# A change to a kernel

A Trainium2 kernel in raw Bass. Each change is traced through the code before it is run; then its result is given, and at the end why.

## The inputs

The reference program's inputs, by name, type and shape:

~~~text
x: float32 [4, 512, 288]
cond_1152: float32 [4, 288]
L0_cond_P: float32 [288, 64]
L0_cond_W: float32 [2016, 288]
L0_cond_b: float32 [2016]
L1_cond_W_qkv: float32 [288, 864]
L1_cond_b_qkv: float32 [864]
L1_cond_W_proj: float32 [288, 288]
L1_cond_b_proj: float32 [288]
L1_cond_W_fc1: float32 [288, 1152]
L1_cond_b_fc1: float32 [1152]
L1_cond_W_fc2: float32 [1152, 288]
L1_cond_b_fc2: float32 [288]
L1_cond_W_ada: float32 [288, 1728]
L1_cond_b_ada: float32 [1728]
L2_cond_w_qkv: float32 [288, 864]
L2_cond_b_qkv: float32 [864]
L2_cond_w_proj: float32 [288, 288]
L2_cond_b_proj: float32 [288]
L2_cond_qn_g: float32 [18]
L2_cond_qn_b: float32 [18]
L2_cond_kn_g: float32 [18]
L2_cond_kn_b: float32 [18]
L2_cond_w1: float32 [288, 1152]
L2_cond_b1: float32 [1152]
L2_cond_w2: float32 [1152, 288]
L2_cond_b2: float32 [288]
L2_cond_w_ada: float32 [288, 1728]
L2_cond_b_ada: float32 [1728]
L3_cond_w_adaln: float32 [288, 1728]
L3_cond_b_adaln: float32 [1728]
L3_cond_w_qkv: float32 [288, 864]
L3_cond_b_qkv: float32 [864]
L3_cond_w_proj: float32 [288, 288]
L3_cond_b_proj: float32 [288]
L3_cond_w_gate: float32 [288, 4]
L3_cond_w1: float32 [4, 288, 1152]
L3_cond_b1: float32 [4, 1152]
L3_cond_w2: float32 [4, 1152, 288]
L3_cond_b2: float32 [4, 288]
~~~

## The kernel

This version passes the check below. Parts that the changes do not touch are left out, as marked.

~~~python
from contextlib import ExitStack
import numpy as np
import concourse.bass as bass
from concourse import mybir
F32 = mybir.dt.float32
F32R = mybir.dt.float32r
ALU = mybir.AluOpType
ACT = mybir.ActivationFunctionType
AX = mybir.AxisListType.X
B, N, C = 4, 512, 288
H, HD = 16, 18
FF = 4 * C
D = 64
LAYERS = 3
EXPERTS = (1, 1, 4)
TT = N // 128
FT = FF // 128
# ... lines 18 to 30 left out
EBASE = [sum(EXPERTS[:l]) for l in range(LAYERS + 1)]
# ... lines 32 to 34 left out
def ticks():
    seq = [("p", 0, i, 0) for i in range(PTICKS)]
    starts_a, starts_m = [], []
    for l in range(LAYERS):
# ... lines 39 to 46 left out
for _l in range(LAYERS):
    PIECES += [("w1", _l, 0, c) for c in range(3)] + [("w2", _l, 0, c) for c in range(3)]
    if _l + 1 < LAYERS:
        PIECES += [("wq", _l + 1, 0, c) for c in range(3)]
for _e in range(1, EXPERTS[-1]):
    PIECES += [("w1", LAYERS - 1, _e, c) for c in range(3)] + [("w2", LAYERS - 1, _e, c) for c in range(3)]
# ... lines 53 to 56 left out
def attention_window(l, b):
    y, z, y2 = b + 1, b - 1, b + 2
    out = [(0, "agate", l, b, 0)]
# ... lines 60 to 65 left out
    proj = (6, 8, 10, 16) if l != 1 else (7, 13, 16, 19)
    if z >= 0:
        out += [(proj[t], "proj", l, z, t) for t in range(TT)]
    if y < B:
        out += [(t, "place", l, y, g) for g, t in enumerate((8, 16, 26 if l == 1 else 24, 32))]
        if l != 1:
            out += [(t, "qk", l, y, j) for j, t in enumerate((2, 4, 12, 19, 26))]
            out += [(t, "v", l, y, k) for k, t in enumerate((14, 21, 22, 24))]
        else:
            for k, t in enumerate((0, 2, 3, 5)):
                out += [(t, "tok", l, y, TT + k), (t + 2, "var", l, y, TT + k)]
            out += [(7, "root", l, y, 1), (9, "inverse", l, y, 1)]
            out += [(t, "qk", l, y, j) for j, t in enumerate((4, 6, 12, 23, 28))]
            out += [(t, "v", l, y, k) for k, t in enumerate((10, 11, 14, 15))]
    if y2 < B:
        out += [(4 + t, "stats1", l, y2, t) for t in range(TT)]
        out += [(12 if l == 1 else 20, "mean1", l, y2, 0)]
        out += [(t, "ln1", l, y2, c) for c, t in enumerate((18, 20, 21) if l == 1 else (27, 28, 30))]
        if l == 1:
            for k, t in enumerate((24, 26, 27, 29)):
                out += [(t, "tok", l, y2, k), (t + 2, "var", l, y2, k)]
            out += [(31, "root", l, y2, 0), (33, "inverse", l, y2, 0)]
    if b == 0:
        out += [(2, "wp", l, 0, 0)] if l > 0 else []
    if b == 1:
        out += [(2, "mlpc", l, 0, 0)]
    if b == B - 1:
        out += [(2 + t, "stats2", l, 0, t) for t in range(TT)] + [(12, "mean2", l, 0, 0)]
        out += [(t, "ln2", l, 0, c) for c, t in enumerate((19, 21, 23))]
        first = PIECE["w1", l, 0, 0]
        out += [(t, "load", l, first + q, 0) for q, t in enumerate((0, 0, 5, 9, 13, 17))]
        out += [(4 + 4 * q, "split", l, first + q, 0) for q in range(6)]
        if l + 1 < LAYERS:
            out += [(t, "load", l, PIECE["wq", l + 1, 0, 0] + q, 0) for q, t in enumerate((21, 26))]
        else:
            out += [(10, "wg", l, 0, 0)]
    return out
def leaving(l):
    out = [(2, "out", l, STEPS - 1, 0), (4, "turn", l, STEPS - 1, 0)]
    out += [(6 + 2 * t, "proj", l, B - 1, t) for t in range(TT)] + [(15, "b2", l, 0, 0)]
    out += [(t // 2, "stats2", l, 1, t) for t in range(TT)] + [(2, "mean2", l, 1, 0)]
    return out + [(t, "ln2", l, 1, c) for c, t in enumerate((9, 11, 13))]
def dense_window(l, v):
    n = l + 1
    out = [(4, "fin", l, v - 1, 0)] if v > 0 else []
    if v == 0:
        out += leaving(l)
        out += [(8, "load", l, PIECE["wq", n, 0, 2], 0)]
        for c in range(3):
            out += [(4 + 5 * c, "centre", n, c, 0)] if n == 1 else []
            out += [(5 + 5 * c, "split", n, PIECE["wq", n, 0, c], 0)]
        out += [(17, "bias", n, 0, 0)]
    if v == 1:
        out += [(0, "ones", n, 0, 0)]
        out += [(t // 2, "stats2", l, 2, t) for t in range(TT)] + [(2, "mean2", l, 2, 0)]
        out += [(t, "ln2", l, 2, c) for c, t in enumerate((7, 9, 11))]
        out += [(10 + t // 2, "stats1", n, 0, t) for t in range(TT)] + [(12, "mean1", n, 0, 0)]
        out += [(t, "ln1", n, 0, c) for c, t in enumerate((17, 19, 21))]
    if v == 2:
        out += [(0, "vones", n, 0, 0)]
        out += [(t // 2, "stats2", l, 3, t) for t in range(TT)] + [(3, "mean2", l, 3, 0)]
        if n != 1:
            out += [(t, "ln2", l, 3, c) for c, t in enumerate((8, 10, 12))]
            out += [(t, "qk", n, 0, j) for j, t in enumerate((5, 7, 9, 13, 15))]
            out += [(t, "place", n, 0, g) for g, t in enumerate((9, 11))]
            out += [(16, "v", n, 0, 0), (17, "v", n, 0, 1)]
            out += [(14 + w, "warm", n, w, 0) for w in range(4)]
        else:
            out += [(t, "ln2", l, 3, c) for c, t in enumerate((10, 12, 14))]
            for k, t in enumerate((5, 6, 7, 8, 9, 11, 13, 15)):
                out += [(t, "tok", n, 0, k), (t + 2, "var", n, 0, k)]
            out += [(10, "root", n, 0, 0), (12, "inverse", n, 0, 0), (17, "root", n, 0, 1), (19, "inverse", n, 0, 1)]
            out += [(16, "qk", n, 0, 0), (17, "qk", n, 0, 1)]
            out += [(t, "place", n, 0, g) for g, t in enumerate((20, 25))]
    if v == 3:
        if n != 1:
            out += [(0, "v", n, 0, 2), (1, "v", n, 0, 3)]
            out += [(w - 4, "warm", n, w, 0) for w in range(4, 16)]
            out += [(6, "max", n, 0, 0)]
            out += [(5 + t // 2, "stats1", n, 1, t) for t in range(TT)] + [(7, "mean1", n, 1, 0)]
            out += [(t, "ln1", n, 1, c) for c, t in enumerate((12, 14, 16))]
        else:
            out += [(t, "v", n, 0, t) for t in range(TT)]
            out += [(t, "qk", n, 0, j) for j, t in ((2, 5), (3, 7), (4, 8))]
            out += [(3 + w, "warm", n, w, 0) for w in range(16)]
            out += [(13, "max", n, 0, 0)]
            out += [(3 + t // 2, "stats1", n, 1, t) for t in range(TT)] + [(5, "mean1", n, 1, 0)]
            out += [(t, "ln1", n, 1, c) for c, t in enumerate((10, 11, 12))]
            for k, t in enumerate((15, 16, 17, 18)):
                out += [(t, "tok", n, 1, k), (t + 2, "var", n, 1, k)]
            out += [(20, "root", n, 1, 0), (22, "inverse", n, 1, 0)]
        out += [(21, "fin", l, 3, 0)]
        out += [(18, "place", n, 0, 2), (18, "place", n, 0, 3)]
    return out
def expert_window(l, v):
    e, b = divmod(v, B)
    out = [(4, "fin", l, v - 1, 0)] if v > 0 else []
    if v == 0:
        out += leaving(l)
    if e == 0:
        out += [(3, "gate", l, b, 0), (5, "gexp", l, b, 0), (7, "weigh", l, b, 0)]
        if 0 < b < B - 1:
            out += [(5 + t // 2, "stats2", l, b + 1, t) for t in range(TT)] + [(7, "mean2", l, b + 1, 0)]
            out += [(t, "ln2", l, b + 1, c) for c, t in enumerate((12, 14, 16))]
    if e + 1 < EXPERTS[l]:
        first = PIECE["w1", l, e + 1, 0]
        if b > 0:
            for q, t in enumerate((6, 12)):
                n = first + 2 * (b - 1) + q
                out += [(t - 6, "load", l, n, 0), (t, "split", l, n, 0)]
    if v == EXPERTS[l] * B - 1:
        out += [(21, "fin", l, v, 0)]
    return out
def opening():
    out = [(0, "ones", 0, 0, 0), (0, "vones", 0, 0, 0)]
    out += [(2 + g, "onerow", 0, 0, g) for g in range(4)]
    for b, (t, u) in enumerate(((0, 1), (2, 3), (6, 7), (9, 10))):
        out += [(t, "ym", 0, b, 0), (u, "l0", 0, b, 0)]
# ... lines 184 to 193 stand in the diff
    out += [(t, "warm", 0, w, 0) for w, t in enumerate((15, 15, 16, 17, 18, 19, 20, 21, 24, 25, 26, 27, 28, 29, 30, 31))]
    out += [(t, "ln1", 0, 1, c) for c, t in enumerate((26, 28, 30))]
    return out + [(23, "max", 0, 0, 0)]
def items():
    out = [(t, *key) for t, *key in opening()]
    for l in range(LAYERS):
        for b in range(B):
            out += [(AT[l] + 32 * b + t, *key) for t, *key in attention_window(l, b)]
        for v in range(B * EXPERTS[l]):
            rows = dense_window(l, v) if EXPERTS[l] == 1 else expert_window(l, v)
            out += [(MT[l] + 2 * FT * v + t, *key) for t, *key in rows]
    out += [(t + 3, "scale", l, b, 1 + (kind == "mean2")) for t, kind, l, b, k in out if kind in ("mean1", "mean2")]
    return sorted(out, key=lambda x: x[0])
ITEMS = items()
ON_BANK = ("ln1", "ln2", "qk", "tok", "v", "max", "proj", "gate")
def number(kinds):
    return {tuple(key): n for n, key in enumerate(key for t, *key in ITEMS if key[0] in kinds)}
MISC = number(ON_BANK)
HELD = number(("ln1", "ln2", "qk"))
HELD_KEYS = list(HELD)
NORM = number(("mean1", "mean2"))
NORM_KEYS = list(NORM)
QKS = number(("qk",))
# ... lines 217 to 224 stand in the diff
    if s >= 2:
        return 3 + (16 * (s - 2) + i) % 3
    if l == 0 and s == 0:
        return (5, 6, 0, 1, 2)[i % 5]
    return 5 + i % 2
def row_room(l, s, i):
    k = 16 * s + i
# ... lines 232 to 244 stand in the diff
    for t, *key in ITEMS:
        if key[0] in LAG[engine]:
            out[min(t + LAG[engine][key[0]], len(TICKS) - 1)].append(tuple(key))
    return out
def query_unit(i):
    return i // 8, 1 - i % 2, i % 8 // 2
def key_unit(u):
    return u % 4 // 2, u % 2, u // 4
def build(nc, a, out):
    with ExitStack() as ctx:
        start = nc.sbuf_base + (-nc.sbuf_base) % 32
        def at(offset, name, shape, dt=F32):
            return nc.alloc_sbuf_tensor_at(name, shape, dt, offset=start + offset)
        ps = ctx.enter_context(nc.psum_tensor("ps", [128, 8, 512], F32))
        sk_rows = nc.dram_tensor("sk_rows", (B, SKP), F32)
        gate_rows = nc.dram_tensor("gate_rows", (LAYERS, B, 2, C), F32).ap()
        heads_t = nc.dram_tensor("heads_t", (B, 2 * H, 2, HD, N), F32).ap()
        o_w1, o_w2, o_qk, o_stage, o_wq, o_v, o_hq, o_ot, o_pr, o_raw, o_wp, o_rest = (
            0, 23040, 43776, 76544, 84736, 102016, 112256, 122496, 134784, 151168, 161408, 166016)
        W1 = [at(o_w1, "W1a", [128, 5, FF], F32R), at(o_qk, "W1b", [128, 5, FF], F32R)]
        W2 = [at(o_w2, "W2a", [128, 2, FT, C], F32R), at(o_qk + 23040, "W2b", [128, 2, FT, C], F32R)]
        QK = at(o_qk, "QK", [128, 4, 2, 2, N], F32R)
        stage = at(o_stage, "stage", [126, 2, 2, N], F32R)
        WQ = at(o_wq, "WQ", [128, 5, 3 * C], F32R)
        V = at(o_v, "V", [128, 2, TT, 320])
        HQ = at(o_hq, "HQ", [128, 5, N], F32R)
        HQ0 = at(o_ot, "HQ0", [128, 5, N], F32R)
        oT = at(o_ot, "oT", [128, 5, N])
        oTok = at(o_ot + 10240, "oTok", [128, 16, 32])
        Pr = at(o_pr, "Pr", [128, 2, 4, N])
        G = at(o_pr, "G", [128, 3, 2, N], F32R)
        g32 = at(o_pr + 12288, "g32", [128, 2, N])
# ... lines 277 to 297 left out
        ada = rest("ada", [128, LAYERS, 3, 4, B])
# ... lines 299 to 308 left out
        agate = rest("agate", [128, 2, C])
# ... lines 310 to 340 left out
        arow = at(o_w1 + 20736, "arow", [B, 2, C])
# ... lines 342 to 379 left out
        ada_in = [sem(f"ada_in{l}") for l in range(LAYERS)]
# ... lines 381 to 493 left out
        def target(kind, l, i):
            return hq(i) if kind == "ln1" else hm(l, i)
        def hq_over(l, b):
            ends = [("v", l, b, TT - 1), ("tok", l, b, 2 * TT - 1) if l == 1 else ("qk", l, b, QT - 1)]
            return max(MISC[k] for k in ends) + 1
        def proj_over(l, b):
            return MISC["proj", l, b, TT - 1] + 1
# ... lines 501 to 517 left out
        def _(sp):
# ... lines 519 to 527 left out
            for l in range(LAYERS):
# ... lines 529 to 531 left out
                return src.broadcast_to([128, C])
            def load_piece(n):
                kind, l, e, c = PIECES[n]
                if n >= 2:
                    sp.wait_ge(raw_lo, n - 1)
                if kind == "w1" and l == 1 and c == 0:
                    sp.wait_ge(misc_full, MISC["qk", 1, B - 1, QT - 1] + 1)
                dst, landed = raw[:, n % 2, :], raw_in[n % 2]
                if kind == "w2":
                    k = 3 * c
                    sp.dma_start(dst[:, 0:3 * C].rearrange("p (t c) -> p t c", c=C),
                                 a[f"w2_{l}"][e, 128 * k:128 * (k + 3), :].rearrange("(t p) c -> p t c", p=128)).then_inc(landed, 16)
                    return
                src, cols = (a["w_qkv"][l], 3 * C) if kind == "wq" else (a[f"w1_{l}"][e], FF)
                if c < 2:
                    sp.dma_start(dst[:, 0:cols], src[128 * c:128 * c + 128, :]).then_inc(landed, 16)
                    return
                for r in range(3):
                    sp.dma_start(dst[32 * r:32 * r + 32, 0:cols], src[256:C, :]).then_inc(landed, 16)
                if kind == "wq":
                    sp.dma_start(dst[BROW:BROW + 2, 0:cols], a["b_qkv"][l:l + 1, :].broadcast_to([2, cols])).then_inc(landed, 16)
            load_piece(0)
            load_piece(1)
            sp.dma_start(WP[:, :, :], a["w_proj"][0]).then_inc(wp_in, 16)
            sp.dma_start(qkcol[:, :, :], a["qkcol"]).then_inc(col_in, 16)
            sp.wait_ge(skew_ev, 4)
            sp.dma_start(sk_rows.ap(), skrow[:, :]).then_inc(skew_out, 16)
            sp.wait_ge(skew_out, 16)
            sp.dma_start(Up[0:32, :, :], bass.AP(sk_rows, 0, [[62, 32], [SKP, B], [1, D]])).then_inc(skew_in, 16)
            sp.wait_ge(consts, 9)
            sp.dma_start(Up[32:64, :, 32:64], bass.AP(sk_rows, 64, [[62, 32], [SKP, B], [1, 32]])).then_inc(skew_in, 16)
            load_piece(2)
            def gate_row(l, v):
# ... lines 565 to 572 stand in the diff
                key = ("qk", l, b, j)
                sp.wait_ge(low_done, HELD[key] + 1)
                z, n = QKS[key] % 2, QROWS[j] // HD
                for part in range(2):
                    sp.dma_start(heads_t[b, 7 * j:7 * j + n, part],
                                 stage[0:QROWS[j], z, part, :].bitcast(F32)).then_inc(heads_out[j], 16)
            def place(l, b, g):
                for j in range(8 * g // 7, (8 * g + 7) // 7 + 1):
                    sp.wait_ge(heads_out[j], 32 * (B * l + b + 1))
                if b > 0:
                    sp.wait_ge(b_full, 16 * (STEPS * l + 4 * (b - 1) + g + 1))
                elif l > 0:
                    sp.wait_ge(b_full, 16 * STEPS * l)
                    if g >= 2:
                        sp.wait_ge(f_full, FT * B * EBASE[l])
                for qk in range(2):
                    for half in range(2):
                        h, r = 8 * g + 4 * qk + 2 * half, HALF * half
                        both, single = (0, QR2) if qk == 0 else (QR1, 0)
                        sp.dma_start(QK[r + both:r + both + 2 * HD, g, qk, :, :].bitcast(F32),
                                     heads_t[b, h:h + 2].rearrange("h p d n -> (p d) h n")).then_inc(qk_in[g], 16)
                        sp.dma_start(QK[r + single:r + single + HD, g, qk, :, :].bitcast(F32),
                                     heads_t[b, h:h + 2, 0].rearrange("h d n -> d h n")).then_inc(qk_in[g], 16)
                if b == 0 and l > 0:
                    one_rows(g)
            def one_rows(g):
                sp.wait_ge(ones_set, 1)
                for half in range(2):
                    row = HALF * half + QROW
                    sp.dma_start(QK[row:row + 1, g, 1, :, :].bitcast(F32),
                                 HQ[BROW:BROW + 1, 4, :].bitcast(F32).unsqueeze(1).broadcast_to([1, 2, N])).then_inc(qk_in[g], 16)
            def place_max(l, s):
# ... lines 605 to 610 left out
            def load_rows(kind, l, b):
                if kind == "wp":
                    sp.wait_ge(acc_free, TT * B * EBASE[l])
                    sp.dma_start(WP[:, :, :], a["w_proj"][l]).then_inc(wp_in, 16)
                elif kind == "agate":
                    n = B * l + b
                    if n == 0:
                        sp.wait_ge(l0_done, B * TT)
                    sp.wait_ge(gate_out, 16 * (2 * l + 1))
                    if n >= 2:
                        sp.wait_ge(misc_free, proj_over(*divmod(n - 2, B)))
                    sp.dma_start(agate[:, n % 2, :], wide(gate_rows[l, b, 0:1, :])).then_inc(agate_in[n % 2], 16)
                elif kind == "mlpc":
                    sp.wait_ge(gate_out, 16 * (2 * l + 2))
                    if l > 0:
                        sp.wait_ge(fin_done, B * l)
                    sp.dma_start(b1col[:, 0:EXPERTS[l], :], a[f"b1_{l}"]).then_inc(mlp_in, 16)
                    for b in range(B):
                        sp.dma_start(gbc[:, b, :], wide(gate_rows[l, b, 1:2, :])).then_inc(mlp_in, 16)
                    if EXPERTS[l] > 1:
                        sp.dma_start(rawg[:, 0:2, :], a["w_gate"][0:256, :].rearrange("(s p) n -> p s n", p=128)).then_inc(mlp_in, 16)
                        for r in range(3):
                            sp.dma_start(rawg[32 * r:32 * r + 32, 2, :], a["w_gate"][256:C, :]).then_inc(mlp_in, 16)
                else:
                    sp.wait_ge(misc_full, proj_over(l, B - 1))
                    for e in range(EXPERTS[l]):
                        sp.dma_start(b2row[:, e, :], wide(a[f"b2_{l}"][e:e + 1])).then_inc(b2_in, 16)
            for todo in agenda("SP"):
                for kind, l, i, k in todo:
                    if kind == "qk":
                        spill(l, i, k)
                    elif kind == "place":
                        place(l, i, k)
                    elif kind == "max":
                        place_max(l, i)
                    elif kind == "load":
# ... lines 647 to 655 stand in the diff
                sp.wait_ge(out_ready, TT * (b + 1))
                sp.dma_start(out[b].rearrange("(t p) c -> p t c", p=128), X[:, TT * b:TT * b + TT, :]).then_inc(out_done, 16)
            sp.wait_ge(out_done, 16 * B)
        @block.gpsimd
        def _(pool):
            pool.memset(ident[:, :], 0.0).then_inc(pool_done, 1)
            pool.memset(below[:, :], 0.0).then_inc(pool_done, 1)
            pool.memset(mask[:, :], 0.0).then_inc(pool_done, 1)
            pool_steps[0] = 3
            pool.wait_ge(pool_done, 3)
            pool.affine_select(out=ident[:, :], in_=ident[:, :], compare_op=ALU.not_equal, fill=1.0,
                               base=0, pattern=[[-1, 128]], channel_multiplier=1).then_inc(consts, 1)
            pool.affine_select(out=below[:, :], in_=below[:, :], compare_op=ALU.is_ge, fill=-1.0,
                               base=0, pattern=[[1, D]], channel_multiplier=-1).then_inc(consts, 1)
            pool.memset(neghalf[:, :], -0.5).then_inc(consts, 1)
            pool.memset(halves[:, 0:1], 0.5).then_inc(consts, 1)
            pool.memset(halves[:, 1:2], -0.5).then_inc(consts, 1)
            pool.affine_select(out=mask[:, :], in_=mask[:, :], compare_op=ALU.is_ge, fill=1.0,
                               base=0, pattern=[[-1, D]], channel_multiplier=1).then_inc(pool_done, 1)
            pool.wait_ge(pool_done, pool_step())
            pool.wait_ge(consts, 5)
            pool.tensor_copy(mask[32:64, 32:64], below[32:64, 32:64]).then_inc(consts, 1)
            pool.wait_ge(consts, 6)
            pool.memset(mask[32:64, 0:32], 0.0).then_inc(consts, 1)
            pool.wait_ge(consts, 7)
            pool.memset(Up[:, :, :], 0.0).then_inc(consts, 1)
            pool.wait_ge(consts, 8)
            pool.tensor_tensor(ident2[:, :], ident[0:D, 0:D], ident[0:D, 0:D], ALU.add).then_inc(consts, 1)
            pool.wait_ge(consts, 9)
            def add_unit(r):
                unit = (ident[0:D, 0:D] if r < DEGREE - 1 else ident2[:, :]).unsqueeze(1).broadcast_to([D, B, D])
                for x in range(2):
# ... lines 688 to 700 left out
            for j in range(D):
                root_pair(j)
                for slot, kind, *args in BACKGROUND:
                    if kind == "split" and slot == j:
# ... lines 705 to 726 left out
            def work(kind, l, i, k):
# ... lines 728 to 743 left out
                elif kind in ("ln1", "ln2", "qk"):
                    h = HELD[key]
                    pool.wait_ge(misc_free, MISC[key] + 1)
                    if kind == "qk":
# ... lines 748 to 760 left out
                elif kind == "proj":
# ... lines 762 to 765 left out
                elif kind == "tok":
# ... lines 767 to 773 left out
                elif kind == "root":
# ... lines 775 to 788 left out
                elif kind == "split":
                    low_weights(i)
                elif kind == "wg":
# ... lines 792 to 811 left out
        def _(dve):
# ... lines 813 to 909 left out
            def finish(l, v):
# ... lines 911 to 913 left out
                dve.wait_ge(fin_done, min(U, B * EBASE[LAYERS - 1])) if U > 0 else None
# ... lines 915 to 932 left out
            def choose(l, b):
                n = MISC["gate", l, b, 0]
# ... lines 935 to 983 left out
            def work(kind, l, i, k):
                key = (kind, l, i, k)
                if kind == "l0":
# ... lines 987 to 1033 left out
                elif kind == "proj":
# ... lines 1035 to 1040 left out
                    dve.tensor_tensor(ptmp[:, p % 2, :], ps[:, 7, 0:C], agate[:, n % 2, :], ALU.mult).then_inc(misc_free, 1)
                elif kind == "var":
                    n = TOK["tok", l, i, k]
# ... lines 1044 to 1048 left out
                elif kind == "root":
# ... lines 1050 to 1059 left out
                elif kind == "inverse":
                    n = ROOT["root", l, i, k]
# ... lines 1062 to 1072 left out
                elif kind == "warm":
# ... lines 1074 to 1077 left out
                elif kind == "gate":
# ... lines 1079 to 1098 left out
        def _(act):
            def high_weights(n):
# ... lines 1101 to 1109 left out
                elif kind != "wq" and e == 1:
                    act.wait_ge(b_full, 16 * STEPS * LAYERS)
# ... lines 1112 to 1120 left out
            act.activation(cexp[:, :, :], ccol[:, :, :], ACT.Exp, scale=-1.0).then_inc(silu_exp, 1)
            def gram_copy(j):
# ... lines 1123 to 1125 left out
                act.activation(RG[:, j % 2, j:D], ps[0:D, 2 + j % 2, j:D], ACT.Copy, scale=4.0).then_inc(g_copied, 1)
            def gram_scale(j):
# ... lines 1128 to 1131 left out
                act.activation(RG2[:, j % 2, j + 1:D], RG[:, j % 2, j + 1:D], ACT.Copy, scale=roots[:, j, 1:2]).then_inc(g_scaled, 1)
# ... lines 1133 to 1135 left out
            def skew_spread():
                act.wait_ge(skew_sum, 1)
                sc = 2.0 ** -SQUARINGS
                for i, x in enumerate((sc, -sc)):
                    act.activation(EX[:, 0, i], Up[:, :, :], ACT.Copy, scale=x / DEGREE).then_inc(exp_ev, 1)
                for i, x in enumerate((sc, -sc)):
                    act.activation(BB[:, i], Up[:, :, :], ACT.Copy, scale=x).then_inc(skew_done, 1)
# ... lines 1143 to 1152 left out
            def exp_copy(r):
                k = 1.0 / (DEGREE - 1 - r) if r < DEGREE - 1 else 1.0
                for x in range(2):
                    act.wait_ge(exp_mm, 2 * r + x + 1)
                    act.activation(EX[:, (r + 1) % 2, x].rearrange("p b j -> p (b j)"), ps[0:D, 6 + x, 0:B * D],
                                   ACT.Copy, scale=k).then_inc(exp_ev, 1)
            def row_copy(l, v, bank):
                n = AROW["arow", l, v, 0]
                act.wait_ge(arow_mm, n + 1)
                if n >= 2:
                    last = [key for key, m in AROW.items() if m == n - 2][0]
                    if last in AGATE:
                        act.wait_ge(gate_out, 16 * (AGATE.index(last) + 1))
                    else:
                        act.wait_ge(acol_mm, ACOL[last] + 1)
                act.activation(arow[:, n % 2, :], ps[0:B, bank, 0:C], ACT.Copy).then_inc(arow_ev, 1)
            def column_copy(l, v, bank):
                n = ACOL["arow", l, v, 0]
                act.wait_ge(acol_mm, n + 1)
                q = (0, 1, 3, 4).index(v)
                act.activation(ada[:, l, 0:2, q, :], ps[:, bank, C:C + 2 * B].rearrange("p (c b) -> p c b", b=B), ACT.Copy)
                act.activation(ada[0:96, l, 2, q, :], ps[0:96, bank, C + 2 * B:C + 3 * B], ACT.Copy).then_inc(acol_ev, 1)
            background = dict(x=xt_copy, y=y_copy, exp=exp_copy, skew=skew_copy, turn=lambda: skew_spread(),
                              high=high_weights, bias=bias_row, arow=row_copy, acol=column_copy)
# ... lines 1177 to 1195 left out
            def scale_rows(key):
# ... lines 1197 to 1201 left out
                for t in range(TT):
                    act.activation(xn[:, t, 0:C], X[:, TT * b + t, :], ACT.Identity, bias=shift[:, t:t + 1],
                                   scale=rstd[:, t:t + 1]).then_inc(xn_part, 1)
                act.wait_ge(xn_part, TT * (i + 1))
                act.activation(xn[:, :, C:C + 64].rearrange("p t (r c) -> p t r c", r=2),
                               xn[:, :, C - 32:C].unsqueeze(2).broadcast_to([128, TT, 2, 32]), ACT.Copy).then_inc(xn_ready, 1)
            def room(kind, l, b):
                if kind == "ln1":
                    if b == 0 and l > 0:
                        act.wait_ge(misc_full, proj_over(l - 1, B - 1))
                    elif b == 1 and l > 0:
                        act.wait_ge(f_full, FT * (B * EBASE[l - 1] + 3))
                    elif b > 1:
                        act.wait_ge(misc_full, hq_over(l, b - 1))
                elif b == 0:
                    act.wait_ge(misc_full, hq_over(l, B - 1))
                elif b == 1:
                    act.wait_ge(av_done, 4 * STEPS * (l + 1))
                elif EXPERTS[l] == 1:
                    if b == 2:
                        act.wait_ge(f_full, FT * (B * EBASE[l] + 1))
                    else:
                        act.wait_ge(b_full, 16 * STEPS * (l + 1))
                elif b == 2:
                    act.wait_ge(misc_full, proj_over(l, B - 1))
                else:
                    act.wait_ge(misc_full, hq_over(l, B - 1))
            def work(kind, l, i, k):
                key = (kind, l, i, k)
                if kind == "ym":
                    act.wait_ge(ym_mm, i + 1)
                    if i >= 2:
# ... lines 1234 to 1245 stand in the diff
                if kind == "bias":
                    bias_row(l)
                    return
                if kind == "scale":
                    scale_rows(("mean1" if k == 1 else "mean2", l, i, 0))
                    return
                if kind == "root":
                    act.wait_ge(var_set, ROOT[key] + 1)
                    act.activation(qroot[:, 1, :, :], qvar[:, ROOT[key] % 2, :, :], ACT.Sqrt).then_inc(root_set, 1)
                    return
                if kind == "wg":
                    act.wait_ge(mlp_in, mlp_in_total(l))
                    for c in range(2):
                        act.activation(Wg[:, c, :], rawg[:, c, :], ACT.Copy).then_inc(wg_hi, 1)
                    act.activation(Wg[0:96, 4, :], rawg[0:96, 2, :], ACT.Copy).then_inc(wg_hi, 1)
                    return
                if kind == "gexp":
                    act.wait_ge(logits, i + 1)
                    act.activation(tmp4[:, 1, :, :], tmp4[:, 0, :, :], ACT.Exp).then_inc(cw_exp, 1)
                    return
                bank = ps[:, 7, :]
                if kind == "max":
                    m = STEPS * l + i
                    act.wait_ge(misc_full, MISC[key] + 1)
                    if m >= 2:
                        act.wait_ge(mrow_in[m % 2], 64 * (m // 2))
                    act.activation(mrow[:, m % 2, :], bank[0:4], ACT.Copy).then_inc(misc_free, 1)
                elif kind == "tok":
                    if i == 0:
                        act.wait_ge(raw_lo, PIECE["wq", l, 0, 2] + 1)
                    else:
                        act.wait_ge(misc_full, MISC["qk", l, i - 1, 2 if k < TT else QT - 1] + 1)
                    act.wait_ge(misc_full, MISC[key] + 1)
                    act.activation(QN[:, k % TT, C * (k // TT):C * (k // TT) + C], bank[:, 0:C], ACT.Copy).then_inc(misc_free, 1)
                elif kind in ("ln1", "ln2"):
                    if k == 0:
                        room(kind, l, i)
                    rows, v = 128 if k < 2 else 96, 0 if kind == "ln1" else 2
                    shift, scale = ada[0:rows, l, k, v, i:i + 1], ada[0:rows, l, k, v + 1, i:i + 1]
                    dst = hold(key)
                    act.wait_ge(misc_full, MISC[key] + 1)
                    act.activation(dst[0:rows], bank[0:rows], ACT.Identity, bias=shift, scale=scale)
                    act.activation(parts(target(kind, l, i), k)[0], bank[0:rows], ACT.Identity,
                                   bias=shift, scale=scale).then_inc(misc_free, 1)
                else:
# ... lines 1291 to 1296 left out
                    if l == 1:
                        act.wait_ge(col_in, 16)
                        bias, scale = qkcol[0:rows, k, 1:2], qkcol[0:rows, k, 0:1]
                        act.activation(dst[0:rows], bank[0:rows], ACT.Identity, bias=bias, scale=scale)
                        act.activation(stage[0:rows, q % 2, 0, :], bank[0:rows], ACT.Identity,
                                       bias=bias, scale=scale).then_inc(misc_free, 1)
# ... lines 1303 to 1305 left out
            def exp_unit(l, s, u):
# ... lines 1307 to 1311 left out
                act.activation(Pr[:, t % 2, 2 * half + pair, :], ps[:, (16 * s + u) % 3, :], ACT.Exp, scale=SCALE).then_inc(b_free, 1)
            def gelu_tile(l, s):
# ... lines 1314 to 1321 left out
                act.activation(g32[:, n % 2, :], ps[:, 4, :], ACT.Gelu if l == 1 else ACT.Gelu_apprx_tanh,
                               bias=b1col[:, e, s % FT:s % FT + 1]).then_inc(f_free, 1)
# ... lines 1324 to 1333 left out
        def _(pe):
# ... lines 1335 to 1396 left out
            def row_product(l, v, bank):
                n = AROW["arow", l, v, 0]
                if v == 0:
                    pe.wait_ge(ada_in[l], 32)
                    pe.wait_ge(silu_done, 1)
                if n > 0:
                    pe.wait_ge(arow_ev, n)
                    pe.wait_ge(acol_ev, sum(m < n for key, m in AROW.items() if key in ACOL))
                if n == 0:
                    pe.wait_ge(y_ev, B)
                for c, rows in enumerate((128, 128, 34)):
                    ins = mm(ps[0:B, bank, 0:C], csil[0:rows, c, :], WA[l][0:rows, c, C * v:C * v + C], start=c == 0, stop=c == 2)
                ins.then_inc(arow_mm, 1)
            def turn_columns(l, v, bank):
                n = AROW["arow", l, v, 0]
                pe.wait_ge(arow_ev, n + 1)
                for c in range(3):
                    for r in range(1 if c < 2 else 3):
                        rows = 128 if c < 2 else 32
                        ins = mm(ps[32 * r:32 * r + rows, bank, C + B * c:C + B * c + B],
                                 arow[:, n % 2, 128 * c:128 * c + rows], ident[0:B, 0:B], start=True, stop=True)
                ins.then_inc(acol_mm, 1)
            background = dict(x=x_transpose, y=y_product, skew=skew_rows, turn=lambda: skew_transpose(), exp=exp_round,
                              arow=row_product, acol=turn_columns)
# ... lines 1421 to 1444 left out
            def query_scores(l, s, i):
# ... lines 1446 to 1461 left out
                if k == 33:
                    if l > 0:
                        pe.wait_ge(f_free, FT * B * EBASE[l])
                    else:
                        pe.wait_ge(acol_ev, len(ACOL))
                        pe.wait_ge(arow_ev, len(AROW))
# ... lines 1468 to 1500 left out
            def hidden(l, s):
                n = FT * B * EBASE[l] + s
                e, b, ft = s // (B * FT), s // FT % B, s % FT
                if ft == 0:
                    pe.wait_ge(low_done, HELD["ln2", l, b, 2] + 1)
# ... lines 1506 to 1518 left out
                if ft == 0:
                    pe.wait_ge(raw_lo, PIECE["w2", l, e, 2] + 1)
                    if s == 0:
                        pe.wait_ge(b_free, 16 * STEPS * (l + 1))
                for t in range(TT):
                    if ft == 0 and s > 0:
                        pe.wait_ge(acc_free, TT * (U - 1) + t + 1)
                    for p, (x, w) in enumerate(((0, 0), (1, 0), (0, 1))):
                        ins = mm(ps[:, t, 0:C], G[:, n % 3, x, 128 * t:128 * t + 128], W2[e % 2][:, w, ft, :],
                                 start=ft == 0 and p == 0, stop=ft == FT - 1 and p == 2)
                    if ft == FT - 1:
                        ins.then_inc(acc_full, 1)
                if ft < FT - 1:
                    ins.then_inc(g_used, 1)
            def work(kind, l, i, k):
                key = (kind, l, i, k)
                if kind == "warm":
                    for x in (2 * i, 2 * i + 1):
                        query_scores(l, x // 16, x % 16)
                    return
                if kind == "ym":
                    pe.wait_ge(mid_ev, 2)
                    pe.wait_ge(y_ev, i + 1)
                    if i > 0:
                        pe.wait_ge(ym_ev, i)
                    mm(ps[0:D, 0, :], Mid[:, i, :], YT[:, i, :], start=True, stop=True).then_inc(ym_mm, 1)
                    return
                if kind == "l0":
                    pe.wait_ge(ym_ev, i + 1)
                    for t in range(TT):
                        n = TT * i + t
                        if n >= 3:
                            pe.wait_ge(l0_done, n - 2)
# ... lines 1552 to 1563 stand in the diff
                bank = ps[:, 7, :]
                if kind in ("ln1", "ln2"):
                    pe.wait_ge(xn_ready, NORM["mean" + kind[-1], l, i, 0] + 1)
                    rows = 128 if k < 2 else 96
                    for t in range(TT):
                        ins = pe.transpose(bank[0:rows, 128 * t:128 * t + 128], xn[:, t, 128 * k:128 * k + rows], ident[:, :])
                elif kind == "qk" and l == 1:
                    pe.wait_ge(qn_ready, TT * (ROOT["root", l, i, 0 if k < 2 else 1] + 1))
                    for t in range(TT):
                        ins = pe.transpose(bank[0:QROWS[k], 128 * t:128 * t + 128], QN[:, t, 126 * k:126 * k + QROWS[k]], ident[:, :])
                elif kind in ("qk", "tok", "v"):
                    pe.wait_ge(low_done, HELD["ln1", l, i, 2] + 1)
                    pe.wait_ge(bias_set, l + 1)
                    pe.wait_ge(ones_set, l + 2)
                    x = hq(i)
                    if kind == "qk":
                        ins = seven(bank[0:QROWS[k]], lambda w, h, r: WQ[0:r, w, 126 * k:126 * k + QROWS[k]],
                                    lambda w, h, r: x[0:r, h, :], QROWK)
                    else:
                        t, c = (k % TT, C * (k // TT)) if kind == "tok" else (k, 2 * C)
                        ins = seven(bank[:, 0:C], lambda w, h, r: x[0:r, h, 128 * t:128 * t + 128],
                                    lambda w, h, r: WQ[0:r, w, c:c + C], QROWK)
                elif kind == "max":
                    pe.wait_ge(a_free, 16 * (STEPS * l + i + 1))
                    for t in range(TT):
                        ins = pe.transpose(bank[0:4, 128 * t:128 * t + 128], negmax[:, (STEPS * l + i) % 2, t, :], ident[:, :])
                elif kind == "proj":
                    pe.wait_ge(wp_in, 16 * (l + 1))
                    pe.wait_ge(ot_ready, STEPS * l + 4 * i + 4)
                    for g in range(4):
                        ins = mm(bank[:, 0:C], oT[:, (STEPS * l + 4 * i + g) % 5, 128 * k:128 * k + 128], WP[:, g, :],
                                 start=g == 0, stop=g == 3)
                else:
                    pe.wait_ge(low_done, HELD["ln2", l, i, 2] + 1)
                    pe.wait_ge(wg_lo, 3)
                    x = hm(l, i)
                    for t in range(TT):
                        ins = seven(bank[:, 4 * t:4 * t + 4], lambda w, h, r: x[0:r, h, 128 * t:128 * t + 128],
                                    lambda w, h, r: Wg[0:r, w, :], KROWS)
                ins.then_inc(misc_full, 1)
            todo = agenda("PE")
            for tick, (what, l, s, u) in enumerate(TICKS):
                tiles = EXPERTS[l] * B * FT
                if what == "m" and u == 0 and s < tiles:
                    hidden(l, s)
                if what == "m" and (u, s) == (1, 0):
                    values(l, STEPS - 1, TT - 1)
                for key in todo[tick]:
                    work(*key)
                if what == "m" and u == 1 and s >= 2:
                    back(l, s - 2)
                if what == "a":
                    for i in (2 * u, 2 * u + 1):
                        key_scores(l, s, i)
                    if s + 2 < STEPS:
                        for i in (2 * u, 2 * u + 1):
                            query_scores(l, s + 2, i)
                    if u == 0 and s > 0:
                        values(l, s - 1, TT - 1)
                    if u in (2, 4, 6):
                        values(l, s, (u - 2) // 2)
BACKGROUND = sorted(
    [(4 + 3 * n, "skew", n) for n in range(4)] + [(20, "turn")] + [(23 + 2 * r, "exp", r) for r in range(ROUNDS)] +
    [(t, "x", n // 3, n % 3) for n, t in enumerate((15, 16, 17, 19, 21, 22, 26, 28, 30, 34, 36, 38))] +
# ... lines 1628 to 1635 stand in the diff
    g = {k: np.asarray(v) for k, v in inputs.items()}
    L = (dict(ada="L1_cond_W_ada", ba="L1_cond_b_ada", wq="L1_cond_W_qkv", bq="L1_cond_b_qkv", wp="L1_cond_W_proj",
              bp="L1_cond_b_proj", w1="L1_cond_W_fc1", b1="L1_cond_b_fc1", w2="L1_cond_W_fc2", b2="L1_cond_b_fc2"),
         dict(ada="L2_cond_w_ada", ba="L2_cond_b_ada", wq="L2_cond_w_qkv", bq="L2_cond_b_qkv", wp="L2_cond_w_proj",
              bp="L2_cond_b_proj", w1="L2_cond_w1", b1="L2_cond_b1", w2="L2_cond_w2", b2="L2_cond_b2"),
         dict(ada="L3_cond_w_adaln", ba="L3_cond_b_adaln", wq="L3_cond_w_qkv", bq="L3_cond_b_qkv",
              wp="L3_cond_w_proj", bp="L3_cond_b_proj", w1="L3_cond_w1", b1="L3_cond_b1", w2="L3_cond_w2",
              b2="L3_cond_b2"))
    f32 = np.float32
    o = {"x": g["x"], "P": g["L0_cond_P"], "PT": g["L0_cond_P"].T}
    iu, ju = np.triu_indices(D, k=1)
    at = np.where(iu < 32, 62 * iu + ju, 62 * (ju - 31) + 2 + iu - 32)
    o["Wsk"] = np.zeros((C + 1, SKP), f32)
    o["Wsk"][:C, at] = g["L0_cond_W"].T
    o["Wsk"][C, at] = g["L0_cond_b"]
    o["cond"] = np.zeros((128, 3, B), f32)
    for c, rows in enumerate((128, 128, 32)):
        o["cond"][:rows, c, :] = g["cond_1152"].T[128 * c:128 * c + rows]
    heads = [(0, 4 * (j // 8) + j % 8) if j % 8 < 4 else (1, 4 * (j // 8) + j % 8 - 4) for j in range(2 * H)]
    order = np.array([C * qk + HD * h + d for qk, h in heads for d in range(HD)] + list(range(2 * C, 3 * C)))
    o["ada_w"] = np.zeros((LAYERS, C + 2, 6 * C), f32)
    o["w_qkv"] = np.zeros((LAYERS, C, 3 * C), f32)
    o["b_qkv"] = np.zeros((LAYERS, 3 * C), f32)
    o["w_proj"] = np.zeros((LAYERS, 128, 4, C), f32)
    o["qkcol"] = np.zeros((126, QT, 2), f32)
    for j, (qk, h) in enumerate(heads):
        rows = slice(HD * (j % 7), HD * (j % 7) + HD)
        o["qkcol"][rows, j // 7, 0] = g["L2_cond_kn_g" if qk else "L2_cond_qn_g"]
        o["qkcol"][rows, j // 7, 1] = g["L2_cond_kn_b" if qk else "L2_cond_qn_b"]
    for l in range(LAYERS):
        n = L[l]
        o["ada_w"][l, :C] = g[n["ada"]]
# ... lines 1668 to 1672 left out
        for h in range(H):
            o["w_proj"][l, 32 * (h % 4):32 * (h % 4) + HD, h // 4, :] = g[n["wp"]][HD * h:HD * h + HD]
# ... lines 1675 to 1679 left out
        o[f"b2_{l}"] = g[n["b2"]].reshape(E, C)
    o["w_gate"] = g["L3_cond_w_gate"]
    return {k: np.ascontiguousarray(v) for k, v in o.items()}
# ... lines 1683 to 1693 left out
~~~

## The check

Each version is built for the chip and then run in the instruction-level simulator with its race detector on. The run must end, and the outputs must be finite and agree with the reference within bounds. A version can fail by a data race, a semaphore race, a deadlock, NaN or inf, wrong values, a read of memory that it has not written, or a refusal by the build. The simulator fills memory that was never written with NaN and refuses most reads of bytes that still belong to an earlier tile. The race detector takes semaphore waits and drains, with what follows from them, as order. Queue order serves between TensorE's matmuls and transposes, except in the row-tile case below; on another engine it does not order a compute instruction's write after an earlier compute instruction's read, whatever the distance. It also counts as data races, when nothing orders them, two engines on one PSUM bank and 32-partition quadrant, reads included; two matmuls from different row tiles of one tiling mode into one bank and quadrant; and two Pool instructions in which different Q7 cores both read or both write the same 16 partitions, the cores being counted from each operand's start partition. A wait on an engine's compute instruction covers its earlier compute instructions. Most reads of SBUF or PSUM bytes last written under another tensor's name are refused, padding included.

## Change 1, to the kernel above

~~~diff
--- before.py
+++ after.py
@@ -184,10 +184,6 @@
     out += [(1, "stats1", 0, 0, t) for t in range(TT)] + [(1, "mean1", 0, 0, 0)]
     out += [(t, "ln1", 0, 0, c) for c, t in enumerate((5, 7, 9))]
     out += [(11, "stats1", 0, 1, t) for t in range(TT)] + [(12, "mean1", 0, 1, 0)]
-    rows = [(2, 1, 0), (3, 1, 1), (4, 1, 2), (6, 1, 3), (8, 1, 4), (10, 1, 5),
-            (12, 2, 0), (16, 2, 1), (18, 2, 2), (20, 2, 3), (22, 2, 4), (24, 2, 5)]
-    for t, l, v in rows:
-        out += [(t, "arow", l, v, 0)] + ([(t + 1, "acol", l, v, 0)] if v not in (2, 5) else [])
     out += [(t, "qk", 0, 0, j) for j, t in enumerate((11, 13, 17, 20, 23))]
     out += [(t, "v", 0, 0, k) for k, t in enumerate((14, 16, 19, 22))]
     out += [(15, "place", 0, 0, 0), (19, "place", 0, 0, 1), (22, "place", 0, 0, 2), (25, "place", 0, 0, 3)]
@@ -217,8 +213,7 @@
 QK_KEYS = list(QKS)
 TOK = number(("tok",))
 ROOT = number(("root",))
-AROW = {("arow", 0, v, 0): v for v in range(6)}
-AROW.update({key: 6 + n for key, n in number(("arow",)).items()})
+AROW = {("arow", l, v, 0): 6 * l + v for l in range(LAYERS) for v in range(6)}
 ACOL = {key: n for n, key in enumerate([key for key in AROW if key[2] not in (2, 5)])}
 AGATE = [key for key in AROW if key[2] in (2, 5)]
 def row_bank(l, s, i):
@@ -232,13 +227,13 @@
     before = [m for m in range(k) if row_bank(l, m // 16, m % 16) == row_bank(l, s, i)]
     return before[-1] + 1 if before else 0
 LAG = {
-    "PE": dict(ym=0, l0=0, arow=0, acol=0, ln1=0, ln2=0, qk=0, tok=0, v=0, max=0, proj=0, gate=0, warm=0),
-    "ACT": dict(ym=0, arow=0, acol=0, scale=0, root=1, ln1=0, ln2=0, qk=0, tok=0, max=0, split=0, bias=0, wg=0, gexp=0),
+    "PE": dict(ym=0, l0=0, ln1=0, ln2=0, qk=0, tok=0, v=0, max=0, proj=0, gate=0, warm=0),
+    "ACT": dict(ym=0, scale=0, root=1, ln1=0, ln2=0, qk=0, tok=0, max=0, split=0, bias=0, wg=0, gexp=0),
     "DVE": dict(l0=0, inverse=0, stats1=0, stats2=0, mean1=0, mean2=0, v=0, proj=0, out=0, turn=0, warm=0, var=0, root=0, centre=0, fin=0,
                 gate=0, weigh=0),
     "POOL": dict(mean1=1, mean2=1, ln1=1, ln2=1, qk=1, out=1, proj=1, tok=1, root=3, split=1, centre=1, fin=1, wg=1,
                  ones=0, vones=0),
-    "SP": dict(arow=0, onerow=0, qk=2, max=1, place=0, load=0, wp=0, agate=0, mlpc=0, b2=0),
+    "SP": dict(onerow=0, qk=2, max=1, place=0, load=0, wp=0, agate=0, mlpc=0, b2=0),
 }
 def agenda(engine):
     out = [[] for _ in TICKS]
@@ -565,8 +560,9 @@
                 key = ("arow", l, v, 0)
                 sp.wait_ge(arow_ev, AROW[key] + 1)
                 sp.dma_start(gate_rows[l, :, v // 3, :], arow[:, AROW[key] % 2, :]).then_inc(gate_out, 16)
-            gate_row(0, 2)
-            gate_row(0, 5)
+            for l in range(LAYERS):
+                gate_row(l, 2)
+                gate_row(l, 5)
             phase_end(sp)
             sp.wait_ge(phase_over, 5)
             def spill(l, b, j):
@@ -647,9 +643,6 @@
                         load_piece(i)
                     elif kind == "onerow":
                         one_rows(k)
-                    elif kind == "arow":
-                        if i in (2, 5):
-                            gate_row(l, i)
                     else:
                         load_rows(kind, l, i)
             for b in range(B):
@@ -1234,12 +1227,6 @@
                         act.wait_ge(l0_mm, TT * (i - 1))
                     act.activation(YM[:, i % 2, :], ps[0:D, 0, :], ACT.Copy).then_inc(ym_ev, 1)
                     return
-                if kind == "arow":
-                    row_copy(l, i, 4)
-                    return
-                if kind == "acol":
-                    column_copy(l, i, 4)
-                    return
                 if kind == "split":
                     high_weights(i)
                     return
@@ -1552,12 +1539,6 @@
                         mm(ps[:, 1 + n % 3, 0:C], YM[:, i % 2, 128 * t:128 * t + 128], PT[:, :],
                            start=True, stop=True).then_inc(l0_mm, 1)
                     return
-                if kind == "arow":
-                    row_product(l, i, 4)
-                    return
-                if kind == "acol":
-                    turn_columns(l, i, 4)
-                    return
                 n = MISC[key]
                 if n > 0:
                     pe.wait_ge(misc_free, n)
@@ -1628,8 +1609,8 @@
     [(t, "y", b) for b, t in enumerate((18, 24, 32, 40))] +
     [(t, "high", n) for n, t in enumerate((28, 32, 46))] + [(t, "split", n) for n, t in enumerate((29, 33, 47))] +
     [(50, "bias", 0)] +
-    [(t, "arow", 0, v, 5) for v, t in enumerate((42, 46, 50, 52, 56, 60))] +
-    [(t, "acol", 0, v, 5) for v, t in ((0, 44), (1, 48), (3, 54), (4, 58))], key=lambda x: x[0])
+    [(41 + 4 * n // 5, kind, l, v, 5) for n, (kind, l, v) in enumerate(
+        (kind, l, v) for l in range(LAYERS) for v in range(6) for kind in ("arow", "acol")[:1 if v in (2, 5) else 2])], key=lambda x: x[0])
 _INS = (["x", "P", "PT", "Wsk", "cond", "ada_w", "w_qkv", "b_qkv", "w_proj", "qkcol",
          "w_gate"] + [f"{n}_{l}" for l in range(LAYERS) for n in ("w1", "b1", "w2", "b2")])
 def layout(inputs):
~~~

### Trace

1. The hunks in order.
   - `opening()` loses the twelve `arow` items of layers 1 and 2 and their `acol` items, which used bank 4.
   - `AROW` becomes `6 * l + v` in closed form.
   - `LAG` loses `arow` and `acol` for PE and ACT, and `arow` for SP.
   - SP issues `gate_row(l, 2)` and `gate_row(l, 5)` for all layers before `phase_end(sp)`, and its `arow` agenda branch goes.
   - ACT and PE `work` lose their `arow`/`acol` branches.
   - `BACKGROUND` now carries all 18 `arow` and 12 `acol` items on bank 5, at slots `41 + 4 * n // 5`.

2. Numbering. The old table gave layer 0 the values 0 to 5 and then `6 + n` in tick order: (1,0) to (1,5), then (2,0) to (2,5). That equals `6 * l + v`, so (1,0) is 6 and (2,5) is 17. `ACOL` still has 12 entries and `AGATE` 6, in the same order. `ITEMS` no longer holds `arow`, but `MISC`, `HELD` and `NORM` never counted it. No number shifts.

3. Order of the 30 new items. The generator yields ten per layer: arow0, acol0, arow1, acol1, arow2, arow3, acol3, arow4, acol4, arow5. `sorted(..., key=lambda x: x[0])` is stable, so items with the same slot keep this order. Slots for n = 0, 1, 2, 3, 4, 5 are 41, 41, 42, 43, 44, 45. In the middle, n = 15 (layer 1, `arow` v=3) has 41 + 12 = 53. The last are n = 28, with 112 // 5 = 22, slot 63, and n = 29, with 116 // 5 = 23, slot 64. Item n = 29 is `("arow", 2, 5)`.

4. Slot 41 against the earlier background items. `row_product` for n = 0 has `pe.wait_ge(y_ev, B)`, and the last `y` item stands at slot 40, before 41. For v = 0 it also waits `ada_in[l]` at 32 and `silu_done`. `WA[1]` and `WA[2]` are guarded by their own `ada_in[l]`. Where the SP loads them is left out, so no fault is claimed there.

5. Do two products in bank 5 collide? PE row n waits `arow_ev` n and `acol_ev` for every earlier `ACOL` entry, and `turn_columns` waits `arow_ev` n + 1 before it writes columns C onward. For n = 6: `arow_ev` >= 6 and `acol_ev` >= 4, so ACT has read the bank before PE rewrites it. `ins.then_inc` sits on the last matmul, and the Trainium skill states that matmuls complete in program order. The bank passes cleanly between PE and ACT.

6. Is `arow[:, n % 2, :]` overwritten too early? `row_copy` for n >= 2 looks at n - 2. At n = 4 the predecessor is (0,2), in `AGATE` at index 0: wait `gate_out` >= 16. At n = 7 it is (0,5): 32. At n = 10 it is (1,2): 48. At n = 13: 64; at n = 16: 80. The next gate DMA after n = 2 is that of n = 5, which follows the copy of n = 4, so only one gate DMA is in flight when such a wait is made. The Trainium skill warns that two DMAs in flight on one semaphore can mix their counts; here the following DMA can only be issued after the wait has passed. The other predecessors use `acol_mm`, `ACOL[last] + 1`. Both sides hold.

7. Does SP block something by waiting here? Before the gate rows it has issued `load_piece(0..2)`, the skew DMAs, `WP` and `qkcol`. The gate loop then waits `arow_ev` 3, 6, 9, 12, 15 and 18, in production order. After it come `phase_end(sp)` and `sp.wait_ge(phase_over, 5)`. SP therefore cannot reach the main phase until `arow_ev` is 18.

8. Removed waits on the later side. `agate` waits `16 * (2 * l + 1)` and `mlpc` waits `16 * (2 * l + 2)`; the total is 96, which covers l = 2. The `k == 33` branch still waits `acol_ev` for 12 and `arow_ev` for 18. Those waits protected bank 4 and now only ask that all rows were made.

9. Bank 5 is also in `(5, 6, 0, 1, 2)[i % 5]` for the first rows of layer 0. The last background user is now (2,5) instead of (0,5). SP reaches its `phase_end` only after `arow_ev` 18, hence after ACT's last read. PE's own phase wait is left out, but the handover point is the same kind as before.

10. Same-slot pairs. Slot 41 now holds both `arow` 0 and `acol` 0, where 42 and 44 stood apart. PE must wait in that slot for `arow_ev` 1 from ACT. ACT's copy needs only `arow_mm`, from PE's earlier instruction. Could ACT be stuck before it, in a gram step of that slot needing a later PE instruction? The bodies at 1177–1195 and 1421–1444 are left out, so this stays open; the printed gram steps give no cycle by themselves.

11. Slot 64. Is it ever visited? The one printed traversal of the slots is Pool's: `for j in range(D):` then `root_pair(j)`, and `if kind == "split" and slot == j`. With `D = 64`, j ends at 63. The gram work is also over columns 0 to 63: `RG[:, j % 2, j:D]` is one column wide at j = 63 and empty at 64. Before the change the largest printed new-row slot was 60. If the PE and ACT loops run over the same range with `slot == j`, n = 29 is matched by no j.

12. Consequence if it is skipped. PE never issues `row_product(2, 5, 5)` and ACT never issues its copy, so `arow_ev` ends at 17. SP's `gate_row(2, 5)` waits `AROW[key] + 1` = 18 and stops before `phase_end(sp)`. The `LAG` and `work` branches for `arow` are gone, so no agenda item could supply it later. `phase_over` cannot then reach 5. That is a hang, not a race or bad data.

13. Whether the PE and ACT loops have a trailing slot is in left-out lines, so step 11 is an inference from Pool's loop and the 64 gram columns. Numbering, buffer reuse and bank handover all close. The fault that would be met first, on every schedule, is the item at slot 64 falling outside `range(D)` and leaving SP waiting for `arow_ev` 18; the same-slot pairing adds a smaller risk of the same kind. The forecast is a deadlock, with a pass as the alternative if those loops visit slot 64.

Verdict before the run: it deadlocks (chance of passing: 39 in 100).

### Result

The version passed the check. It also gave the right result on a Trainium2 chip.

## Why change 1 passed

A near version deadlocked:

~~~text
DeadlockException: Deadlock detected!
simulate(): machine quiescent with 42 timeline(s) still parked — deadlock:
  core 0 I-13454: parked on SemWait { wait: SyncWait { sync_type: semaphore, id: 146, ant_name: Some("acol_ev"), wait_mode: sem_ge_imm, wait_value: Some(2), wait_reg: None }, receive_overhead_ns: 29 }
  core 0 I-1593: parked on SemWait { wait: SyncWait { sync_type: semaphore, id: 115, ant_name: Some("g_copied"), wait_mode: sem_ge_imm, wait_value: Some(45), wait_reg: None }, receive_overhead_ns: 35 }
[cut]
~~~

From that version to this one:

~~~diff
--- before.py
+++ after.py
@@ -1610,6 +1610,6 @@
     [(t, "high", n) for n, t in enumerate((28, 32, 46))] + [(t, "split", n) for n, t in enumerate((29, 33, 47))] +
     [(50, "bias", 0)] +
-    [(41 + (7 * (6 * l + v)) // 5, "arow", l, v, 5) for l in range(LAYERS) for v in range(6)] +
-    [(41 + (7 * (6 * l + v) + 3) // 5, "acol", l, v, 5) for l in range(LAYERS) for v in (0, 1, 3, 4)], key=lambda x: x[0])
+    [(41 + 4 * n // 5, kind, l, v, 5) for n, (kind, l, v) in enumerate(
+        (kind, l, v) for l in range(LAYERS) for v in range(6) for kind in ("arow", "acol")[:1 if v in (2, 5) else 2])], key=lambda x: x[0])
 _INS = (["x", "P", "PT", "Wsk", "cond", "ada_w", "w_qkv", "b_qkv", "w_proj", "qkcol",
          "w_gate"] + [f"{n}_{l}" for l in range(LAYERS) for n in ("w1", "b1", "w2", "b2")])
~~~

The easiest place to break was the order of the items in `BACKGROUND`. For n > 0, `row_product` makes `pe.wait_ge(acol_ev, sum(m < n for key, m in AROW.items() if key in ACOL))` before its matmuls. The increment it needs comes from ACT's `column_copy`, which waits `acol_mm` from `turn_columns` on PE. So on PE each column turn has to be issued before the next row product.

The new line takes the items from one generator, `for kind in ("arow", "acol")[:1 if v in (2, 5) else 2]`. Its slots `41 + 4 * n // 5` never decrease, and `sorted` is stable, so items in one slot (n = 0 and 1, 5 and 6, and so on by fives to 25 and 26) keep row, turn.

The near version lists all `arow` items before all `acol` items. Its `arow` for v = 2 gets 41 + 14 // 5 = 43, and its `acol` for v = 1 gets 41 + 10 // 5 = 43. In that tie the row sorts first, so PE waits `acol_ev` for 2 before the turn that leads to it. That matches `acol_ev` with `wait_value: Some(2)`. The `g_copied` wait for 45 is likely a follower; the message names no pair. The rule comes from the code.

On the chip this version gave the right result.

The trace in hindsight. Step 11 went wrong. From Pool's `for j in range(D):` it took the bound for PE and ACT. The only test printed in that loop is `kind == "split" and slot == j`, and the splits stand at 29, 33 and 47, so its bound says nothing about slot 64. The arithmetic (n = 29 at 64) is right; the pass implies that the item is issued, since SP's `gate_row(2, 5)` waits `arow_ev` for 18. Step 13 put the fault "on every schedule" although it had just called step 11 an inference and still allowed a pass if those loops visit slot 64.

Step 10 left the same-slot pair open, though steps 3 and 5 held what closes the part between the rows and turns themselves: stable sort, row before turn, and the `acol_ev` wait. Walking the shared slots (41, 45, 49, 53, 57 and 61) in that order shows no row or turn that waits on a later one. The gram steps that step 10 asked about are in left-out lines, and only the pass answers for them. Step 9 rested its handover on the old code doing the same kind of thing.

To carry over. When items that wait on each other on an in-order engine are given computed slots, check the ties: list each shared slot in its sorted order and confirm that every wait's producer comes earlier. A bound printed for one engine's loop does not give another engine's.
